# Splitting the last block's first column range into two halves across the final matmuls, adds and stores

A Trainium2 kernel in raw Bass, reviewed for correctness before it was run.

## The reference

~~~python
import numpy as np
import jax
import jax.numpy as jnp
def _softmax(x, axis=-1):
    return jax.nn.softmax(x, axis=axis)
def _gelu(x):
    return jax.nn.gelu(x, approximate=True)
def _silu(x):
    return jax.nn.silu(x)
def _sigmoid(x):
    return jax.nn.sigmoid(x)
def _layernorm(x, axis=-1, eps=1e-05):
    m = jnp.mean(x, axis=axis, keepdims=True)
    v = jnp.var(x, axis=axis, keepdims=True)
    return (x - m) / jnp.sqrt(v + eps)
def _scatter_add(tgt, idx, src, axis=0):
    return tgt.at[idx].add(src)
def _segment_sum(src, seg, n):
    return jax.ops.segment_sum(src, seg, n)
kernel_name = 'mk_adaln_ffn_d1_seqx_r8_59cd53'
def setup_inputs(seed: int=0):
    np.random.seed(seed)
    _w = jnp.asarray
    def _rec_inputs():
        import jax
        import jax.numpy as jnp
        _rk = jax.random.key(seed)
        x = -0.000125 + 0.9999 * jax.random.normal(jax.random.fold_in(_rk, 1), (8, 128, 512), jnp.float32)
        _lenS = 128 - jax.random.randint(jax.random.fold_in(_rk, 7), (8,), 0, max(1, 128 // 4) + 1, jnp.int32)
        _lenS2 = 128 - jax.random.randint(jax.random.fold_in(_rk, 8), (8,), 0, max(1, 128 // 4) + 1, jnp.int32)
        itok_B_0_23 = jax.random.randint(jax.random.fold_in(_rk, 11), (8,), 0, 24, jnp.int32)
        return (x, itok_B_0_23)
    x, itok_B_0_23 = _rec_inputs()
    def _L0_cond_setup():
        import jax, jax.numpy as jnp
        import numpy as np
        R = 16
        ALPHA = 32
        SCALING = ALPHA / R
        SLOTS = 32
        IN_F = 512
        OUT_F = 512
        B, T = (8, 128)
        key = jax.random.key(seed)
        k1, k2, k3, k4, k5, k6 = jax.random.split(key, 6)
        x = jax.random.normal(k1, (B, T, IN_F), dtype=jnp.float32)
        adapter_mapping = jax.random.randint(k2, (B,), 0, SLOTS, dtype=jnp.int32)
        W = jax.random.normal(k3, (OUT_F, IN_F), dtype=jnp.float32) * 0.02
        b = jax.random.normal(k4, (OUT_F,), dtype=jnp.float32) * 0.02
        lora_As = jax.random.normal(k5, (SLOTS, IN_F, R), dtype=jnp.float32) * 0.02
        lora_Bs = jax.random.normal(k6, (SLOTS, R, OUT_F), dtype=jnp.float32) * 0.02
        return {'x': x, 'adapter_mapping': adapter_mapping, 'W': W, 'b': b, 'lora_As': lora_As, 'lora_Bs': lora_Bs}
    _L0_cond_all = _L0_cond_setup()
    _L0_cond_in = {k: v for k, v in _L0_cond_all.items() if k in ('W', 'b', 'lora_As', 'lora_Bs')}
    del _L0_cond_all
    def _L0_ffn_setup():
        import jax, jax.numpy as jnp
        import numpy as np
        NUM_EXPERTS = 8
        TOP_K = 2
        RANK = 16
        LORA_ALPHA = 32
        SCALING = LORA_ALPHA / RANK
        key = jax.random.key(seed)
        ks = jax.random.split(key, 6)
        B, S, D_IN, D_OUT = (4, 256, 512, 512)
        x = jax.random.normal(ks[0], (B, S, D_IN), dtype=jnp.float32)
        W_base = jax.random.normal(ks[1], (D_OUT, D_IN), dtype=jnp.float32) * 0.02
        b_base = jax.random.normal(ks[2], (D_OUT,), dtype=jnp.float32) * 0.02
        W_router = jax.random.normal(ks[3], (NUM_EXPERTS, D_IN), dtype=jnp.float32) * 0.02
        A = jax.random.normal(ks[4], (NUM_EXPERTS, RANK, D_IN), dtype=jnp.float32) * 0.02
        Bm = jax.random.normal(ks[5], (D_OUT, RANK), dtype=jnp.float32) * 0.02
        Bm = jnp.broadcast_to(Bm, (NUM_EXPERTS, D_OUT, RANK)) * jnp.arange(1, NUM_EXPERTS + 1, dtype=jnp.float32)[:, None, None] * 0.2
        return {'x': x, 'W_base': W_base, 'b_base': b_base, 'W_router': W_router, 'A': A, 'B': Bm}
    _L0_ffn_all = _L0_ffn_setup()
    _L0_ffn_in = {k: v for k, v in _L0_ffn_all.items() if k in ('W_base', 'b_base', 'W_router', 'A', 'B')}
    del _L0_ffn_all
    return {'x': x, 'itok_B_0_23': itok_B_0_23, 'L0_cond_W': _L0_cond_in['W'], 'L0_cond_b': _L0_cond_in['b'], 'L0_cond_lora_As': _L0_cond_in['lora_As'], 'L0_cond_lora_Bs': _L0_cond_in['lora_Bs'], 'L0_ffn_W_base': _L0_ffn_in['W_base'], 'L0_ffn_b_base': _L0_ffn_in['b_base'], 'L0_ffn_W_router': _L0_ffn_in['W_router'], 'L0_ffn_A': _L0_ffn_in['A'], 'L0_ffn_B': _L0_ffn_in['B']}
def reference(x, itok_B_0_23, L0_cond_W, L0_cond_b, L0_cond_lora_As, L0_cond_lora_Bs, L0_ffn_W_base, L0_ffn_b_base, L0_ffn_W_router, L0_ffn_A, L0_ffn_B):
    import jax
    import jax.numpy as jnp
    def _L0_cond_ref(x, adapter_mapping, W, b, lora_As, lora_Bs):
        import jax, jax.numpy as jnp
        import numpy as np
        R = 16
        ALPHA = 32
        SCALING = ALPHA / R
        SLOTS = 32
        IN_F = 512
        OUT_F = 512
        B, T = (8, 128)
        base_out = jnp.einsum('bti,oi->bto', x, W) + b
        A = lora_As[adapter_mapping]
        Bm = lora_Bs[adapter_mapping]
        lora_h = jnp.einsum('bti,bir->btr', x, A)
        lora_out = jnp.einsum('btr,bro->bto', lora_h, Bm)
        return base_out + lora_out * SCALING
    def _L0_ffn_ref(x, W_base, b_base, W_router, A, B):
        import jax, jax.numpy as jnp
        import numpy as np
        NUM_EXPERTS = 8
        TOP_K = 2
        RANK = 16
        LORA_ALPHA = 32
        SCALING = LORA_ALPHA / RANK
        bs, seq, d_in = x.shape
        T = bs * seq
        xf = x.reshape(T, d_in)
        base = xf @ W_base.T + b_base
        logits = xf @ W_router.T
        rw, sel = jax.lax.top_k(logits, TOP_K)
        rw = jax.nn.softmax(rw, axis=-1)
        onehot = jax.nn.one_hot(sel, NUM_EXPERTS, dtype=rw.dtype)
        w = jnp.einsum('tk,tke->te', rw, onehot)
        h = jnp.einsum('td,erd->ter', xf, A)
        lora = jnp.einsum('ter,te,eor->to', h, w, B) * SCALING
        return (base + lora).reshape(bs, seq, -1)
    x = x + _L0_ffn_ref(_L0_cond_ref(x, itok_B_0_23, L0_cond_W, L0_cond_b, L0_cond_lora_As, L0_cond_lora_Bs), L0_ffn_W_base, L0_ffn_b_base, L0_ffn_W_router, L0_ffn_A, L0_ffn_B)
    return x
_drawn_inputs = setup_inputs
def setup_inputs(seed=0):
    import zlib
    import numpy as np
    out = dict(_drawn_inputs(seed))
    spreads = {}
    factors = {'L0_cond_b': 5.398, 'L0_ffn_b_base': 2.906, 'L0_ffn_W_router': 2.826, 'L0_ffn_A': 7.18}
    for name, (base, spread) in spreads.items():
        noise = np.random.default_rng([zlib.crc32(name.encode()), seed]).standard_normal(out[name].shape)
        drawn = base * np.exp(spread * noise) if base else spread * noise
        out[name] = jnp.asarray(drawn.astype(out[name].dtype))
    for name, factor in factors.items():
        out[name] = (out[name] * factor).astype(out[name].dtype)
    return out
~~~

## The kernel before

This version passed the check below.

~~~python
from contextlib import ExitStack
import concourse.bass as bass
from concourse import mybir
F32 = mybir.dt.float32
F32R = mybir.dt.float32r
BF16 = mybir.dt.bfloat16
I32 = mybir.dt.int32
U32 = mybir.dt.uint32
ALU = mybir.AluOpType
ACT = mybir.ActivationFunctionType
P = 128
D = 512
KB = D // P
NB = 8
R = 16
NE = 8
SLOTS = 32
IDLE = 28
SCALING = 2.0
WC = D + NE + NE * R
PAIRS = NB // 2
PT = 2 * P
AHEAD = 4
HP = P // 2
CH = D + WC
CB = CH + 4
NT = NE + NE * R
QB = 280
QA = D - QB
WA = NT + QA
COLS = [slice(0, QB), slice(QB, WC)]
W0_PIECES = [slice(D // 2, D), slice(0, D // 2), slice(D, D + QB), slice(D + QB, CB)]
HSTEP = P + R
LROW, HROW, CROW = 2 * R, 4 * R, 6 * R
GK = CROW + 4
AW = R + WA + R
T0 = 512 - P
PARTS = [(b, s) for b in range(NB - 2) for s in range(2)] + [(NB - 2, 1), (NB - 1, 1), (NB - 2, 0), (NB - 1, 0)]
def nth(b, s):
    return PARTS.index((b, s)) + 1
def build(nc, x, xn_in, w, tbl, idx, bbase, bt, out):
    with ExitStack() as ctx:
        def sb(name, shape, dt=F32):
            return ctx.enter_context(nc.sbuf_tensor(name, shape, dt))
        def sem(name):
            return ctx.enter_context(nc.semaphore(name))
        wt = sb("wt", [P, KB, CB])
        xt = sb("xt", [P, PAIRS, KB, PT])
        xn = sb("xn", [P, NB, D])
        ab = sb("ab", [P, NB, 2, KB, R])
        btt = sb("btt", [P, D])
        idx_sb = sb("idx_sb", [1, NB], I32)
        wt_hi = sb("wt_hi", [P, KB, CH], F32R)
        wt_lo = sb("wt_lo", [P, KB, CH], F32R)
        x_hi = sb("x_hi", [P, PAIRS, KB, PT], F32R)
        x_lo = sb("x_lo", [P, PAIRS, KB, PT], F32R)
        as_hl = sb("as_hl", [P, NB, KB, 2, R], F32R)
        bs_hi = sb("bs_hi", [P, KB, NB, R], F32R)
        bs_lo = sb("bs_lo", [P, KB, NB, R], F32R)
        bt_hi = sb("bt_hi", [P, D], F32R)
        bt_lo = sb("bt_lo", [P, D], F32R)
        am = sb("am", [P, KB, 2, AW], F32R)
        bm = sb("bm", [P, KB, 2, QB], F32R)
        g_hl = sb("g_hl", [P, 2, WC], F32R)
        g_st = sb("g_st", [P, PAIRS, WC], F32R)
        bsum = sb("bsum", [P, WC])
        bsum_st = sb("bsum_st", [P, WC], F32R)
        cb_hl = sb("cb_hl", [HP + 1, 2, WC], F32R)
        c_hl, bb_hl = cb_hl[0:1], cb_hl[HP:HP + 1]
        h_stack = sb("h_stack", [P, PAIRS, 2 * HSTEP])
        h_t = sb("h_t", [P, PAIRS, 2, P], F32R)
        top = sb("top", [P, PAIRS, 2, 8])
        top_at = sb("top_at", [P, PAIRS, 2, 8], U32)
        onehot = sb("onehot", [P, PAIRS, 2, 2, NE])
        diff = sb("diff", [P, PAIRS, 2, 2])
        wk = sb("wk", [P, PAIRS, 2, 2])
        whot = sb("whot", [P, PAIRS, 2, 2, NE])
        we = sb("we", [P, PAIRS, 2, NE])
        hw = sb("hw", [P, PAIRS, 2, P])
        hw_flat = hw[:].rearrange("p a t c -> p (a t c)")
        upper, bb = hw_flat[0:HP, 0:WC], hw_flat[HP:HP + 1, 0:WC]
        hw_hi = sb("hw_hi", [P, NB, P], F32R)
        hw_lo = sb("hw_lo", [P, NB, P], F32R)
        ident = sb("ident", [P, P])
        ones = sb("ones", [P, P])
        ones_r = sb("ones_r", [P, P], F32R)
        iota = sb("iota", [P, NE])
        ps = ctx.enter_context(nc.psum_tensor("ps", [P, 8, 512], F32))
        G_BANK, C_BANK = 0, 2
        def first_bank(p):
            return 0 if p % 2 else 4
        def a_bank(b):
            return ps[:, first_bank(b // 2) + b % 2, :]
        def b_bank(b):
            return ps[:, first_bank(b // 2) + 2 + b % 2, :]
        def x_rounded(p, n):
            return 2 * p + n + 1 if p < 2 else 3 + p
        def rt_at(b):
            return 0 if b % 2 else R
        def a_scratch(p):
            n = first_bank(p)
            return ps[:, n:n + 2, T0:]
        def b_scratch(p):
            n = first_bank(p) + 2
            return ps[:, n:n + 2, T0:]
        def across(p, even, odd, width):
            at = first_bank(p) * 512 + even
            step = 512 + odd - even
            flat = ps[:].rearrange("p b c -> p (b c)")
            return flat[:, at:at + 2 * step].rearrange("p (t c) -> p t c", t=2)[:, :, 0:width]
        w0_in = [sem(f"w0_in{n}") for n in range(len(W0_PIECES))]
        w_in = [sem(f"w_in{k}") for k in range(KB)]
        w1_rest_in = sem("w1_rest_in")
        idx_in = sem("idx_in")
        ab_in = sem("ab_in")
        x_in = [sem(f"x_in{p}") for p in range(PAIRS)]
        xn_in_done = [sem(f"xn_in{p}") for p in range(PAIRS)]
        bt_in = sem("bt_in")
        bbase_in = sem("bbase_in")
        const = sem("const")
        id_zero = sem("id_zero")
        ones_rounded = sem("ones_rounded")
        w0_hi_done = sem("w0_hi_done")
        w0_first_done = sem("w0_first_done")
        b0_hi_done = sem("b0_hi_done")
        w1_hi_done = sem("w1_hi_done")
        w_hi_done = sem("w_hi_done")
        wc_hi_done = sem("wc_hi_done")
        w_lo_done = sem("w_lo_done")
        wc_lo_done = sem("wc_lo_done")
        ab_hi_done = sem("ab_hi_done")
        bs_lo_done = sem("bs_lo_done")
        as_lo_done = sem("as_lo_done")
        bt_hi_done = sem("bt_hi_done")
        bt_lo_done = sem("bt_lo_done")
        x_hi_done = sem("x_hi_done")
        x_lo_done = sem("x_lo_done")
        m_done = sem("m_done")
        m_hi_done = sem("m_hi_done")
        m_lo_done = sem("m_lo_done")
        bsum_first = sem("bsum_first")
        bsum_done = sem("bsum_done")
        upper_done = sem("upper_done")
        halves_done = sem("halves_done")
        bsum_hi_done = sem("bsum_hi_done")
        bsum_lo_done = sem("bsum_lo_done")
        g_done = sem("g_done")
        g_hi_done = sem("g_hi_done")
        g_lo_done = sem("g_lo_done")
        bb_hi_done = sem("bb_hi_done")
        bb_lo_done = sem("bb_lo_done")
        c_done = sem("c_done")
        c_hi_done = sem("c_hi_done")
        c_lo_done = sem("c_lo_done")
        gst_in = [sem(f"gst_in{p}") for p in range(PAIRS)]
        cst_in = sem("cst_in")
        as_put = sem("as_put")
        a_done = sem("a_done")
        stack_done = sem("stack_done")
        ht_ps = sem("ht_ps")
        ht_done = sem("ht_done")
        ht_lo_done = sem("ht_lo_done")
        slot_done = sem("slot_done")
        diff_done = sem("diff_done")
        share_done = sem("share_done")
        hw_done = sem("hw_done")
        hwt_ps = sem("hwt_ps")
        hw_hi_done = sem("hw_hi_done")
        hw_lo_done = sem("hw_lo_done")
        dve_step = sem("dve_step")
        f_done = sem("f_done")
        out_ready = sem("out_ready")
        out_written = sem("out_written")
        block = ctx.enter_context(nc.Block())
        @block.sync
        def _(sp):
            for n in (0, 1):
                sp.dma_start(wt[:, 0, W0_PIECES[n]], w[:, 0, W0_PIECES[n]]).then_inc(w0_in[n], 16)
            sp.dma_start(wt[:, 1, D:CB], w[:, 1, D:CB]).then_inc(w_in[1], 16)
            sp.dma_start(wt[:, 1, 0:D], w[:, 1, 0:D]).then_inc(w1_rest_in, 16)
            for k in range(2, KB):
                sp.dma_start(wt[:, k, :], w[:, k, :]).then_inc(w_in[k], 16)
            sp.dma_start(xt[:, 0], x[:, 0]).then_inc(x_in[0], 16)
            sp.wait_ge(idx_in, 16)
            _, slots = nc.values_load_multi_w_load_instructions(
                idx_sb[0:1, :], engines=[mybir.EngineType.SP], min_val=0, max_val=SLOTS - 1)
            for b, slot in enumerate(slots):
                sp.dma_start(ab[:, b].rearrange("p c k r -> p (c k r)"),
                             tbl[bass.ds(slot, 1)].rearrange("s p n -> (s p) n")).then_inc(ab_in, 16)
            sp.dma_start(xt[:, 1], x[:, 1]).then_inc(x_in[1], 16)
            sp.dma_start(btt[:], bt).then_inc(bt_in, 16)
            for p in range(2, PAIRS):
                sp.dma_start(xt[:, p], x[:, p]).then_inc(x_in[p], 16)
            sp.dma_start(bb, bbase).then_inc(bbase_in, 16)
            def spread(row, src):
                sp.dma_start(g_st[row:row + 1, :, :].bitcast(F32),
                             src.bitcast(F32).to_broadcast([1, PAIRS, WC])).then_inc(cst_in, 16)
            sp.wait_ge(bb_hi_done, 1)
            spread(CROW, bb_hl[:, 0:1, :])
            sp.wait_ge(bb_lo_done, 1)
            spread(CROW + 1, bb_hl[:, 1:2, :])
            for p in range(PAIRS):
                rows = slice(2 * R * p, 2 * R * (p + 1))
                if p == 0:
                    sp.wait_ge(g_hi_done, 2)
                sp.dma_start(g_st[0:LROW, p, :].bitcast(F32),
                             g_hl[rows, 0, :].bitcast(F32)).then_inc(gst_in[p], 16)
                sp.dma_start(g_st[HROW:CROW, p, :].bitcast(F32),
                             g_hl[rows, 0, :].bitcast(F32)).then_inc(gst_in[p], 16)
                if p == 0:
                    sp.wait_ge(g_lo_done, 2)
                sp.dma_start(g_st[LROW:HROW, p, :].bitcast(F32),
                             g_hl[rows, 1, :].bitcast(F32)).then_inc(gst_in[p], 16)
                if p == 0:
                    sp.wait_ge(c_hi_done, 2)
                    sp.wait_ge(c_lo_done, 2)
                    for i in range(2):
                        spread(CROW + 2 + i, c_hl[:, i:i + 1, :])
            for p in range(PAIRS):
                sp.dma_start(xn[:, 2 * p:2 * p + 2, :],
                             xn_in[2 * p:2 * p + 2].rearrange("b p c -> p b c")).then_inc(xn_in_done[p], 16)
            for b in range(NB - 2):
                sp.wait_ge(out_ready, nth(b, 1))
                sp.dma_start(out[b], xn[:, b, :]).then_inc(out_written, 16)
            sp.wait_ge(out_ready, nth(NB - 1, 1))
            sp.dma_start(out[NB - 1, :, QB:D], xn[:, NB - 1, QB:D]).then_inc(out_written, 16)
            sp.wait_ge(out_ready, nth(NB - 2, 0))
            sp.dma_start(out[NB - 2], xn[:, NB - 2, :]).then_inc(out_written, 16)
            sp.wait_ge(out_ready, nth(NB - 1, 0))
            sp.dma_start(out[NB - 1, :, 0:QB], xn[:, NB - 1, 0:QB]).then_inc(out_written, 16)
            sp.wait_ge(out_written, 16 * (NB + 1))
        @block.gpsimd
        def _(pool):
            nc.gpsimd.memset(ident[:], 0.0).then_inc(id_zero, 1)
            nc.gpsimd.memset(ones[:], 1.0).then_inc(const, 1)
            nc.gpsimd.memset(h_stack[:], 0.0).then_inc(id_zero, 1)
            pool.wait_ge(id_zero, 2)
            nc.gpsimd.affine_select(out=ident[:], in_=ident[:], compare_op=ALU.not_equal, fill=1.0, base=0,
                                    pattern=[[-1, P]], channel_multiplier=1).then_inc(const, 1)
            for t in range(2):
                nc.gpsimd.memset(h_stack[:, :, t * P + CROW:t * P + GK], 1.0 / SCALING).then_inc(const, 1)
            nc.gpsimd.iota(iota[:], pattern=[[1, NE]], base=0, channel_multiplier=0,
                           allow_small_or_imprecise_dtypes=True).then_inc(const, 1)
            pool.wait_ge(const, 1)
            nc.gpsimd.tensor_copy(ones_r[:], ones[:]).then_inc(ones_rounded, 1)
            def x_split(p, n):
                pool.wait_ge(x_hi_done, x_rounded(p, n))
                k = slice(2 * n, 2 * n + 2)
                nc.gpsimd.tensor_tensor(x_lo[:, p, k, :], xt[:, p, k, :], x_hi[:, p, k, :].bitcast(F32),
                                        ALU.subtract).then_inc(x_lo_done, 1)
            def put_adapter(b):
                if b >= 2:
                    pool.wait_ge(a_done, b - 1)
                at = AW - R if b % 2 else 0
                nc.gpsimd.tensor_copy(am[:, :, :, at:at + R], as_hl[:, b].bitcast(F32)).then_inc(as_put, 1)
            pool.wait_ge(bs_lo_done, 1)
            pool.wait_ge(ab_hi_done, 2)
            nc.gpsimd.tensor_tensor(as_hl[:, :, :, 1, :], ab[:, :, 0], as_hl[:, :, :, 0, :].bitcast(F32),
                                    ALU.subtract).then_inc(as_lo_done, 1)
            pool.wait_ge(as_lo_done, 1)
            put_adapter(0)
            put_adapter(1)
            for p in range(2):
                for n in range(2):
                    x_split(p, n)
            put_adapter(2)
            x_split(2, 0)
            put_adapter(3)
            x_split(2, 1)
            put_adapter(4)
            x_split(3, 0)
            put_adapter(5)
            x_split(3, 1)
            put_adapter(6)
            put_adapter(7)
        @block.scalar
        def _(act):
            def hi(dst, src):
                return nc.scalar.activation(dst, src, ACT.Copy)
            for n in (2, 3):
                act.dma_start(wt[:, 0, W0_PIECES[n]], w[:, 0, W0_PIECES[n]]).then_inc(w0_in[n], 16)
            act.dma_start(idx_sb[:], idx).then_inc(idx_in, 16)
            act.wait_ge(w0_in[0], 16)
            for i in (2, 3):
                c = slice(i * P, (i + 1) * P)
                hi(wt_hi[:, 0, c], wt[:, 0, c]).then_inc(w0_hi_done, 1)
            act.wait_ge(w0_in[3], 16)
            hi(wt_hi[:, 0, D + QB:CH], wt[:, 0, D + QB:CH]).then_inc(wc_hi_done, 1)
            act.wait_ge(w0_in[2], 16)
            nc.scalar.activation(bsum[:], wt[:, 0, D:CH], ACT.Copy,
                                 scale=wt[:, 0, CH:CH + 1]).then_inc(bsum_first, 1)
            def w_high(k):
                act.wait_ge(w_in[k], 16)
                hi(wt_hi[:, k, D:CH], wt[:, k, D:CH]).then_inc(wc_hi_done, 1)
                if k > 1:
                    hi(wt_hi[:, k, 0:D], wt[:, k, 0:D]).then_inc(w_hi_done, 1)
            def x_high(p):
                act.wait_ge(x_in[p], 16)
                step = 2 if p < 2 else KB
                for k in range(0, KB, step):
                    hi(x_hi[:, p, k:k + step, :], xt[:, p, k:k + step, :]).then_inc(x_hi_done, 1)
            w_high(1)
            w_high(2)
            w_high(3)
            x_high(0)
            act.wait_ge(ab_in, 16 * NB)
            hi(bs_hi[:].rearrange("p k b r -> p b k r"), ab[:, :, 1]).then_inc(ab_hi_done, 1)
            hi(as_hl[:, :, :, 0, :], ab[:, :, 0]).then_inc(ab_hi_done, 1)
            for i in range(KB):
                if i == 1:
                    act.wait_ge(halves_done, 1)
                    hi(bsum_st[0:HP], bsum[0:HP]).then_inc(bsum_hi_done, 1)
                act.wait_ge(m_done, i + 1)
                hi(bm[:, i, 0, :], ps[:, 2 * i, 0:QB]).then_inc(m_hi_done, 1)
                hi(am[:, i, 0, R:R + WA], ps[:, 2 * i + 1, 0:WA]).then_inc(m_hi_done, 1)
            act.wait_ge(bbase_in, 16)
            hi(bb_hl[:, 0], bb).then_inc(bb_hi_done, 1)
            x_high(1)
            act.wait_ge(bt_in, 16)
            nc.scalar.activation(bt_hi[:], btt[:], ACT.Copy, scale=SCALING).then_inc(bt_hi_done, 1)
            act.wait_ge(g_done, 1)
            for s, c in enumerate(COLS):
                hi(g_hl[:, 0, c], ps[:, G_BANK + s, 0:c.stop - c.start]).then_inc(g_hi_done, 1)
            act.wait_ge(c_done, 1)
            for s, c in enumerate(COLS):
                hi(c_hl[0:1, 0, c], ps[0:1, C_BANK + s, 0:c.stop - c.start]).then_inc(c_hi_done, 1)
            x_high(2)
            x_high(3)
            def stack_t(p):
                act.wait_ge(ht_ps, p + 1)
                nc.scalar.activation(h_t[0:GK, p], b_scratch(p)[0:GK], ACT.Copy,
                                     scale=SCALING).then_inc(ht_done, 1)
            def shares(p):
                act.wait_ge(diff_done, p + 1)
                nc.scalar.activation(wk[:, p], diff[:, p], ACT.Sigmoid).then_inc(share_done, 1)
            def weighted_hi(p):
                act.wait_ge(hwt_ps, p + 1)
                hi(hw_hi[:, 2 * p:2 * p + 2, :], a_scratch(p)).then_inc(hw_hi_done, 1)
            for p in range(PAIRS):
                stack_t(p)
                shares(p)
                weighted_hi(p)
        @block.vector
        def _(dve):
            steps = [0]
            def link(ins):
                steps[0] += 1
                ins.then_inc(dve_step, 1)
                dve.wait_ge(dve_step, steps[0])
            def lo(dst, src, high):
                return nc.vector.tensor_tensor(dst, src, high.bitcast(F32), ALU.subtract)
            def bias_sum(k):
                if k == 1:
                    dve.wait_ge(bsum_first, 1)
                else:
                    dve.wait_ge(bsum_done, k - 1)
                nc.vector.scalar_tensor_tensor(out=bsum[:], in0=wt[:, k, D:CH], scalar=wt[:, k, CH:CH + 1],
                                               in1=bsum[:], op0=ALU.mult, op1=ALU.add).then_inc(bsum_done, 1)
            b0 = slice(D, D + QB)
            dve.wait_ge(w0_in[2], 16)
            nc.vector.tensor_copy(wt_hi[:, 0, b0], wt[:, 0, b0]).then_inc(b0_hi_done, 1)
            dve.wait_ge(b0_hi_done, 1)
            lo(wt_lo[:, 0, b0], wt[:, 0, b0], wt_hi[:, 0, b0]).then_inc(wc_lo_done, 1)
            dve.wait_ge(w0_in[1], 16)
            nc.vector.tensor_copy(wt_hi[:, 0, 0:D // 2], wt[:, 0, 0:D // 2]).then_inc(w0_first_done, 1)
            dve.wait_ge(wc_hi_done, 1)
            lo(wt_lo[:, 0, D + QB:CH], wt[:, 0, D + QB:CH], wt_hi[:, 0, D + QB:CH]).then_inc(wc_lo_done, 1)
            dve.wait_ge(w0_first_done, 1)
            dve.wait_ge(w0_hi_done, 2)
            lo(wt_lo[:, 0, 0:D], wt[:, 0, 0:D], wt_hi[:, 0, 0:D]).then_inc(w_lo_done, 1)
            for k in range(1, KB):
                if k == 1:
                    dve.wait_ge(w1_rest_in, 16)
                    nc.vector.tensor_copy(wt_hi[:, 1, 0:D], wt[:, 1, 0:D]).then_inc(w1_hi_done, 1)
                dve.wait_ge(wc_hi_done, k + 1)
                lo(wt_lo[:, k, D:CH], wt[:, k, D:CH], wt_hi[:, k, D:CH]).then_inc(wc_lo_done, 1)
                if k == 1:
                    dve.wait_ge(w1_hi_done, 1)
                else:
                    dve.wait_ge(w_hi_done, k - 1)
                lo(wt_lo[:, k, 0:D], wt[:, k, 0:D], wt_hi[:, k, 0:D]).then_inc(w_lo_done, 1)
                if k > 1:
                    bias_sum(k - 1)
            bias_sum(KB - 1)
            dve.wait_ge(bsum_done, KB - 1)
            nc.vector.tensor_copy(upper, bsum[HP:P]).then_inc(upper_done, 1)
            dve.wait_ge(upper_done, 1)
            nc.vector.tensor_tensor(bsum[0:HP], bsum[0:HP], upper, ALU.add).then_inc(halves_done, 1)
            dve.wait_ge(ab_hi_done, 1)
            lo(bs_lo[:].rearrange("p k b r -> p b k r"), ab[:, :, 1],
               bs_hi[:].rearrange("p k b r -> p b k r")).then_inc(bs_lo_done, 1)
            for i in range(KB):
                if i == 1:
                    dve.wait_ge(bsum_hi_done, 1)
                    lo(bsum_st[HP:P], bsum[0:HP], bsum_st[0:HP]).then_inc(bsum_lo_done, 1)
                dve.wait_ge(m_hi_done, 2 * i + 1)
                lo(bm[:, i, 1, :], ps[:, 2 * i, 0:QB], bm[:, i, 0, :]).then_inc(m_lo_done, 1)
                dve.wait_ge(m_hi_done, 2 * i + 2)
                lo(am[:, i, 1, R:R + WA], ps[:, 2 * i + 1, 0:WA], am[:, i, 0, R:R + WA]).then_inc(m_lo_done, 1)
            dve.wait_ge(bb_hi_done, 1)
            lo(bb_hl[:, 1], bb, bb_hl[:, 0]).then_inc(bb_lo_done, 1)
            for s, c in enumerate(COLS):
                dve.wait_ge(g_hi_done, s + 1)
                lo(g_hl[:, 1, c], ps[:, G_BANK + s, 0:c.stop - c.start], g_hl[:, 0, c]).then_inc(g_lo_done, 1)
            for s, c in enumerate(COLS):
                dve.wait_ge(c_hi_done, s + 1)
                lo(c_hl[0:1, 1, c], ps[0:1, C_BANK + s, 0:c.stop - c.start],
                   c_hl[0:1, 0, c]).then_inc(c_lo_done, 1)
            dve.wait_ge(bt_hi_done, 1)
            nc.vector.scalar_tensor_tensor(out=bt_lo[:], in0=btt[:], scalar=SCALING, in1=bt_hi[:].bitcast(F32),
                                           op0=ALU.mult, op1=ALU.subtract).then_inc(bt_lo_done, 1)
            def stack(p):
                copies = h_stack[:, p].rearrange("p (t c) -> p t c", t=2)[:, :, 0:CROW]
                dve.wait_ge(a_done, 2 * p + 2)
                if p == 0:
                    dve.wait_ge(const, 5)
                nc.vector.tensor_copy(
                    copies.rearrange("p t (l c) -> p t l c", l=3)[:, :, :, 0:R],
                    across(p, 0, WA, R)[:, :, None, :].to_broadcast([P, 2, 3, R])).then_inc(stack_done, 1)
            def split(p):
                rows = slice(HROW, CROW)
                dve.wait_ge(ht_done, p + 1)
                nc.vector.scalar_tensor_tensor(
                    out=h_t[rows, p], in0=b_scratch(p)[rows], scalar=SCALING,
                    in1=h_t[rows, p].bitcast(F32), op0=ALU.mult, op1=ALU.subtract).then_inc(ht_lo_done, 1)
            def choose(p):
                logits = [a_bank(2 * p + t)[:, rt_at(t):rt_at(t) + NE] for t in range(2)]
                dve.wait_ge(slot_done, p + 1)
                for t in range(2):
                    link(nc.vector.max(top[:, p, t, :], logits[t]))
                nc.vector.tensor_tensor(diff[:, p], top[:, p, :, 0:2], top[:, p, :, 1::-1],
                                        ALU.subtract).then_inc(diff_done, 1)
                for t in range(2):
                    link(nc.vector.max_index(top_at[:, p, t, :], top[:, p, t, :], logits[t]))
                link(nc.vector.tensor_tensor(
                    onehot[:, p], iota[:, None, None, :].to_broadcast([P, 2, 2, NE]),
                    top_at[:, p, :, 0:2, None].to_broadcast([P, 2, 2, NE]), ALU.is_equal))
            def weigh(p):
                dve.wait_ge(share_done, p + 1)
                link(nc.vector.tensor_tensor(whot[:, p], onehot[:, p],
                                             wk[:, p, :, :, None].to_broadcast([P, 2, 2, NE]), ALU.mult))
                link(nc.vector.tensor_tensor(we[:, p], whot[:, p, :, 0, :], whot[:, p, :, 1, :], ALU.add))
                nc.vector.tensor_tensor(
                    hw[:, p].rearrange("p t (e r) -> p t e r", e=NE),
                    across(p, R + NE, NE, P).rearrange("p t (e r) -> p t e r", e=NE),
                    we[:, p, :, :, None].to_broadcast([P, 2, NE, R]), ALU.mult).then_inc(hw_done, 1)
            def weighted_lo(p):
                dve.wait_ge(hw_hi_done, p + 1)
                lo(hw_lo[:, 2 * p:2 * p + 2, :], a_scratch(p), hw_hi[:, 2 * p:2 * p + 2, :]).then_inc(hw_lo_done, 1)
            def finish(b, s):
                if nth(b, s) % 4 == 1:
                    dve.wait_ge(xn_in_done[b // 2], 16)
                at = rt_at(b) + NT
                c, src = ((slice(0, QB), b_bank(b)[:, 0:QB]), (slice(QB, D), a_bank(b)[:, at:at + QA]))[s]
                dve.wait_ge(f_done, nth(b, s))
                nc.vector.tensor_tensor(xn[:, b, c], src, xn[:, b, c], ALU.add).then_inc(out_ready, 1)
            def finish_block(b):
                finish(b, 0)
                finish(b, 1)
            stack(0)
            split(0)
            choose(0)
            weigh(0)
            stack(1)
            weighted_lo(0)
            split(1)
            choose(1)
            finish_block(0)
            weigh(1)
            finish_block(1)
            weighted_lo(1)
            stack(2)
            finish_block(2)
            split(2)
            finish_block(3)
            choose(2)
            weigh(2)
            stack(3)
            weighted_lo(2)
            split(3)
            choose(3)
            weigh(3)
            finish_block(4)
            weighted_lo(3)
            finish_block(5)
            finish(6, 1)
            finish(7, 1)
            finish(6, 0)
            finish(7, 0)
        @block.tensor
        def _(pe):
            mm = nc.tensor.matmul
            one = nc.const_aps.tensor(1.0, [P, P], BF16)
            for _ in range(IDLE):
                mm(ps[:, 7, 0:P], one, one, start=True, stop=True)
            def m_part(k, i, s, a, c, first=False, last=False):
                cols = COLS[s]
                return mm(ps[:, 2 * i + s, 0:cols.stop - cols.start], a[:, k, i * P:(i + 1) * P],
                          c[:, k, D + cols.start:D + cols.stop], start=first, stop=last)
            pe.wait_ge(b0_hi_done, 1)
            for pair in ((2, 3), (0, 1)):
                if pair[0] == 0:
                    pe.wait_ge(w0_first_done, 1)
                for i in pair:
                    if i >= 2:
                        pe.wait_ge(w0_hi_done, i - 1)
                    m_part(0, i, 0, wt_hi, wt_hi, first=True)
                pe.wait_ge(wc_lo_done, 1)
                for i in pair:
                    m_part(0, i, 0, wt_hi, wt_lo)
            pe.wait_ge(wc_hi_done, 1)
            for i in range(KB):
                m_part(0, i, 1, wt_hi, wt_hi, first=True)
            pe.wait_ge(wc_lo_done, 2)
            for i in range(KB):
                m_part(0, i, 1, wt_hi, wt_lo)
            pe.wait_ge(w_lo_done, 1)
            for s in range(2):
                for i in range(KB):
                    m_part(0, i, s, wt_lo, wt_hi)
            for k in range(1, KB - 1):
                if k == 1:
                    pe.wait_ge(w1_hi_done, 1)
                else:
                    pe.wait_ge(w_hi_done, k - 1)
                pe.wait_ge(wc_hi_done, k + 1)
                for s in range(2):
                    for i in range(KB):
                        m_part(k, i, s, wt_hi, wt_hi)
                pe.wait_ge(wc_lo_done, k + 2)
                for s in range(2):
                    for i in range(KB):
                        m_part(k, i, s, wt_hi, wt_lo)
                pe.wait_ge(w_lo_done, k + 1)
                for s in range(2):
                    for i in range(KB):
                        m_part(k, i, s, wt_lo, wt_hi)
            k = KB - 1
            pe.wait_ge(w_hi_done, KB - 2)
            pe.wait_ge(wc_hi_done, KB)
            pe.wait_ge(wc_lo_done, KB + 1)
            pe.wait_ge(w_lo_done, KB)
            for i in range(KB):
                for s in range(2):
                    m_part(k, i, s, wt_hi, wt_hi)
                    m_part(k, i, s, wt_hi, wt_lo)
                    last = m_part(k, i, s, wt_lo, wt_hi, last=True)
                last.then_inc(m_done, 1)
            pe.wait_ge(ab_hi_done, 1)
            pe.wait_ge(bs_lo_done, 1)
            pe.wait_ge(m_lo_done, 2)
            for s, c in enumerate(COLS):
                for k in range(KB):
                    for n, (a, v) in enumerate(((bs_hi, wt_hi), (bs_hi, wt_lo), (bs_lo, wt_hi))):
                        last = mm(ps[:, G_BANK + s, 0:c.stop - c.start], a[:, k].rearrange("p b r -> p (b r)"),
                                  v[:, k, D + c.start:D + c.stop],
                                  start=(k == 0 and n == 0), stop=(k == KB - 1 and n == 2))
            last.then_inc(g_done, 1)
            pe.wait_ge(ones_rounded, 1)
            pe.wait_ge(bsum_hi_done, 1)
            pe.wait_ge(bsum_lo_done, 1)
            pe.wait_ge(m_lo_done, 4)
            for s, c in enumerate(COLS):
                last = mm(ps[:, C_BANK + s, 0:c.stop - c.start], ones_r[:], bsum_st[:, c], start=True, stop=True)
            last.then_inc(c_done, 1)
            def routed(b, rows=range(KB)):
                if b == 0:
                    pe.wait_ge(m_lo_done, 2 * KB)
                if b == 2:
                    pe.wait_ge(g_lo_done, 2)
                if rows[0] == 0:
                    if b % 2 == 0:
                        pe.wait_ge(x_hi_done, x_rounded(b // 2, 1))
                        pe.wait_ge(x_lo_done, b + 2)
                    if b >= AHEAD:
                        pe.wait_ge(out_ready, nth(b - AHEAD, 1))
                    pe.wait_ge(as_put, b + 1)
                at = R if b % 2 else 0
                p, tok = b // 2, slice((b % 2) * P, (b % 2 + 1) * P)
                for i in rows:
                    for n, (v, level) in enumerate(((x_hi, 0), (x_hi, 1), (x_lo, 0))):
                        last = mm(a_bank(b)[:, 0:R + WA], v[:, p, i, tok], am[:, i, level, at:at + R + WA],
                                  start=(i == 0 and n == 0), stop=False, skip_group_check=True)
                if rows[-1] == KB - 1:
                    last.then_inc(a_done, 1)
            def plain(b, rows=range(KB)):
                pe.wait_ge(ht_lo_done, b // 2 + 1)
                p, tok = b // 2, slice((b % 2) * P, (b % 2 + 1) * P)
                for i in rows:
                    for n, (v, level) in enumerate(((x_hi, 0), (x_hi, 1), (x_lo, 0))):
                        mm(b_bank(b)[:, 0:QB], v[:, p, i, tok], bm[:, i, level, :],
                           start=(i == 0 and n == 0), stop=False, skip_group_check=True)
            def stack_transpose(p):
                if p == 0:
                    pe.wait_ge(const, 2)
                if p == 1:
                    pe.wait_ge(c_lo_done, 2)
                pe.wait_ge(stack_done, p + 1)
                for t in range(2):
                    last = mm(b_bank(2 * p + t)[0:GK, T0:], h_stack[:, p, t * P:t * P + GK], ident[:],
                              is_transpose=True, start=True, stop=True, skip_group_check=True)
                last.then_inc(ht_ps, 1)
            def slots_routed(p):
                if p == 0:
                    pe.wait_ge(cst_in, 64)
                pe.wait_ge(ht_lo_done, p + 1)
                pe.wait_ge(gst_in[p], 48)
                for t in range(2):
                    at = rt_at(t)
                    last = mm(a_bank(2 * p + t)[:, at:at + WA], h_t[0:GK, p, t, :], g_st[0:GK, p, QB:WC],
                              start=False, stop=False, skip_group_check=True)
                last.then_inc(slot_done, 1)
            def slots_plain(b):
                mm(b_bank(b)[:, 0:QB], h_t[0:GK, b // 2, b % 2, :], g_st[0:GK, b // 2, 0:QB],
                   start=False, stop=False, skip_group_check=True)
            def weighted_transpose(p):
                pe.wait_ge(hw_done, p + 1)
                for t in range(2):
                    last = mm(a_bank(2 * p + t)[:, T0:], hw[:, p, t, :], ident[:],
                              is_transpose=True, start=False, stop=False, skip_group_check=True)
                last.then_inc(hwt_ps, 1)
            def experts(b, s):
                if b == 0 and s == 0:
                    pe.wait_ge(bt_hi_done, 1)
                    pe.wait_ge(bt_lo_done, 1)
                pe.wait_ge(hw_lo_done, b // 2 + 1)
                at = rt_at(b) + NT
                dst, c = ((b_bank(b)[:, 0:QB], slice(0, QB)), (a_bank(b)[:, at:at + QA], slice(QB, D)))[s]
                for n, (v, m) in enumerate(((hw_hi, bt_hi), (hw_hi, bt_lo), (hw_lo, bt_hi))):
                    last = mm(dst, v[:, b, :], m[:, c], start=False, stop=(n == 2), skip_group_check=True)
                last.then_inc(f_done, 1)
            def experts_block(b):
                experts(b, 0)
                experts(b, 1)
            routed(0)
            routed(1)
            routed(2, range(0, 2))
            stack_transpose(0)
            routed(2, range(2, KB))
            slots_routed(0)
            routed(3)
            plain(0)
            weighted_transpose(0)
            stack_transpose(1)
            plain(1)
            slots_plain(0)
            slots_plain(1)
            slots_routed(1)
            experts_block(0)
            experts_block(1)
            plain(2)
            plain(3)
            slots_plain(2)
            slots_plain(3)
            routed(4)
            weighted_transpose(1)
            routed(5)
            experts_block(2)
            stack_transpose(2)
            experts_block(3)
            routed(6, range(0, 2))
            slots_routed(2)
            routed(6, range(2, KB))
            routed(7)
            weighted_transpose(2)
            plain(4, range(0, 1))
            stack_transpose(3)
            plain(4, range(1, KB))
            plain(5, range(0, 1))
            slots_routed(3)
            plain(5, range(1, KB))
            slots_plain(4)
            slots_plain(5)
            experts_block(4)
            experts_block(5)
            weighted_transpose(3)
            plain(6)
            experts(6, 1)
            experts(7, 1)
            slots_plain(6)
            experts(6, 0)
            plain(7)
            slots_plain(7)
            experts(7, 0)
def kernel(**inputs):
    import numpy as np
    import concourse.bacc as bacc
    from concourse.bass_utils import run_bass_kernel_spmd
    def a(name):
        return np.asarray(inputs[name])
    def blocks(m):
        return m.reshape(m.shape[0] // P, P, m.shape[1]).transpose(1, 0, 2)
    x = a("x").reshape(PAIRS, PT, KB, P).transpose(3, 0, 2, 1)
    wb, b_base = a("L0_ffn_W_base"), a("L0_ffn_b_base")
    wc = np.concatenate([wb[:QB], a("L0_ffn_W_router"), a("L0_ffn_A").reshape(NE * R, D), wb[QB:]])
    bias = np.repeat(a("L0_cond_b").reshape(KB, P).T[:, :, None], CB - CH, axis=2)
    w = np.concatenate([blocks(a("L0_cond_W")), blocks(wc.T), bias], axis=2)
    by_slot = [m.reshape(SLOTS, KB, P, R).transpose(0, 2, 1, 3).reshape(SLOTS, P, KB * R)
               for m in (a("L0_cond_lora_As"), a("L0_cond_lora_Bs").transpose(0, 2, 1))]
    arrays = {
        "x_t": x,
        "x_n": a("x"),
        "w_chunks": w,
        "adapters": np.concatenate(by_slot, axis=2),
        "slots": a("itok_B_0_23").reshape(1, NB),
        "b_base": np.concatenate([b_base[:QB], np.zeros(NT, b_base.dtype), b_base[QB:]]).reshape(1, WC),
        "b_t": a("L0_ffn_B").transpose(0, 2, 1).reshape(NE * R, D),
    }
    arrays = {k: np.ascontiguousarray(v) for k, v in arrays.items()}
    nc = bacc.Bacc("TRN2", target_bir_lowering=False, num_devices=1)
    args = [nc.dram_tensor(k, v.shape, mybir.dt.from_np(v.dtype), kind="ExternalInput").ap()
            for k, v in arrays.items()]
    args.append(nc.dram_tensor("out_n", (NB, P, D), F32, kind="ExternalOutput").ap())
    build(nc, *args)
    got = run_bass_kernel_spmd(nc, [arrays], core_ids=[0]).results[0]["out_n"]
    return np.asarray(got)
~~~

## The change

The end of the kernel is a serial chain: the last block's plain matmuls, then its slot and expert terms, then one vector add over 280 columns, then one store. The change cuts those columns of block 7 into two halves of `TAIL = QB // 2` = 140. The first three contraction chunks stay full width. The fourth chunk, the slot term and the expert term then run per half, so the first half can be added to the residual and stored while TensorE completes the second. A part `(NB - 1, 2)` at the end of `PARTS` carries the new semaphore counts, and `part_cols` gives TensorE and VectorE the same column ranges.

~~~diff
--- before.py
+++ after.py
@@ -34,11 +34,18 @@
 LROW, HROW, CROW = 2 * R, 4 * R, 6 * R
 GK = CROW + 4
 AW = R + WA + R
 T0 = 512 - P
-PARTS = [(b, s) for b in range(NB - 2) for s in range(2)] + [(NB - 2, 1), (NB - 1, 1), (NB - 2, 0), (NB - 1, 0)]
+PARTS = [(b, s) for b in range(NB - 2) for s in range(2)] + [(NB - 2, 1), (NB - 1, 1), (NB - 2, 0), (NB - 1, 0), (NB - 1, 2)]
+TAIL = QB // 2
 def nth(b, s):
     return PARTS.index((b, s)) + 1
+def part_cols(b, s):
+    if s == 1:
+        return slice(QB, D)
+    if s == 2:
+        return slice(TAIL, QB)
+    return slice(0, TAIL if b == NB - 1 else QB)
 def build(nc, x, xn_in, w, tbl, idx, bbase, bt, out):
     with ExitStack() as ctx:
         def sb(name, shape, dt=F32):
             return ctx.enter_context(nc.sbuf_tensor(name, shape, dt))
@@ -226,10 +233,12 @@
             sp.dma_start(out[NB - 1, :, QB:D], xn[:, NB - 1, QB:D]).then_inc(out_written, 16)
             sp.wait_ge(out_ready, nth(NB - 2, 0))
             sp.dma_start(out[NB - 2], xn[:, NB - 2, :]).then_inc(out_written, 16)
             sp.wait_ge(out_ready, nth(NB - 1, 0))
-            sp.dma_start(out[NB - 1, :, 0:QB], xn[:, NB - 1, 0:QB]).then_inc(out_written, 16)
-            sp.wait_ge(out_written, 16 * (NB + 1))
+            sp.dma_start(out[NB - 1, :, 0:TAIL], xn[:, NB - 1, 0:TAIL]).then_inc(out_written, 16)
+            sp.wait_ge(out_ready, nth(NB - 1, 2))
+            sp.dma_start(out[NB - 1, :, TAIL:QB], xn[:, NB - 1, TAIL:QB]).then_inc(out_written, 16)
+            sp.wait_ge(out_written, 16 * (NB + 2))
         @block.gpsimd
         def _(pool):
             nc.gpsimd.memset(ident[:], 0.0).then_inc(id_zero, 1)
             nc.gpsimd.memset(ones[:], 1.0).then_inc(const, 1)
@@ -447,12 +456,13 @@
             def weighted_lo(p):
                 dve.wait_ge(hw_hi_done, p + 1)
                 lo(hw_lo[:, 2 * p:2 * p + 2, :], a_scratch(p), hw_hi[:, 2 * p:2 * p + 2, :]).then_inc(hw_lo_done, 1)
             def finish(b, s):
-                if nth(b, s) % 4 == 1:
+                if s < 2 and nth(b, s) % 4 == 1:
                     dve.wait_ge(xn_in_done[b // 2], 16)
                 at = rt_at(b) + NT
-                c, src = ((slice(0, QB), b_bank(b)[:, 0:QB]), (slice(QB, D), a_bank(b)[:, at:at + QA]))[s]
+                c = part_cols(b, s)
+                src = a_bank(b)[:, at:at + QA] if s == 1 else b_bank(b)[:, c]
                 dve.wait_ge(f_done, nth(b, s))
                 nc.vector.tensor_tensor(xn[:, b, c], src, xn[:, b, c], ALU.add).then_inc(out_ready, 1)
             def finish_block(b):
                 finish(b, 0)
@@ -486,8 +496,9 @@
             finish(6, 1)
             finish(7, 1)
             finish(6, 0)
             finish(7, 0)
+            finish(7, 2)
         @block.tensor
         def _(pe):
             mm = nc.tensor.matmul
             one = nc.const_aps.tensor(1.0, [P, P], BF16)
@@ -582,14 +593,14 @@
                         last = mm(a_bank(b)[:, 0:R + WA], v[:, p, i, tok], am[:, i, level, at:at + R + WA],
                                   start=(i == 0 and n == 0), stop=False, skip_group_check=True)
                 if rows[-1] == KB - 1:
                     last.then_inc(a_done, 1)
-            def plain(b, rows=range(KB)):
+            def plain(b, rows=range(KB), c=slice(0, QB)):
                 pe.wait_ge(ht_lo_done, b // 2 + 1)
                 p, tok = b // 2, slice((b % 2) * P, (b % 2 + 1) * P)
                 for i in rows:
                     for n, (v, level) in enumerate(((x_hi, 0), (x_hi, 1), (x_lo, 0))):
-                        mm(b_bank(b)[:, 0:QB], v[:, p, i, tok], bm[:, i, level, :],
+                        mm(b_bank(b)[:, c], v[:, p, i, tok], bm[:, i, level, c],
                            start=(i == 0 and n == 0), stop=False, skip_group_check=True)
             def stack_transpose(p):
                 if p == 0:
                     pe.wait_ge(const, 2)
@@ -609,10 +620,10 @@
                     at = rt_at(t)
                     last = mm(a_bank(2 * p + t)[:, at:at + WA], h_t[0:GK, p, t, :], g_st[0:GK, p, QB:WC],
                               start=False, stop=False, skip_group_check=True)
                 last.then_inc(slot_done, 1)
-            def slots_plain(b):
-                mm(b_bank(b)[:, 0:QB], h_t[0:GK, b // 2, b % 2, :], g_st[0:GK, b // 2, 0:QB],
+            def slots_plain(b, c=slice(0, QB)):
+                mm(b_bank(b)[:, c], h_t[0:GK, b // 2, b % 2, :], g_st[0:GK, b // 2, c],
                    start=False, stop=False, skip_group_check=True)
             def weighted_transpose(p):
                 pe.wait_ge(hw_done, p + 1)
                 for t in range(2):
@@ -624,9 +635,10 @@
                     pe.wait_ge(bt_hi_done, 1)
                     pe.wait_ge(bt_lo_done, 1)
                 pe.wait_ge(hw_lo_done, b // 2 + 1)
                 at = rt_at(b) + NT
-                dst, c = ((b_bank(b)[:, 0:QB], slice(0, QB)), (a_bank(b)[:, at:at + QA], slice(QB, D)))[s]
+                c = part_cols(b, s)
+                dst = a_bank(b)[:, at:at + QA] if s == 1 else b_bank(b)[:, c]
                 for n, (v, m) in enumerate(((hw_hi, bt_hi), (hw_hi, bt_lo), (hw_lo, bt_hi))):
                     last = mm(dst, v[:, b, :], m[:, c], start=False, stop=(n == 2), skip_group_check=True)
                 last.then_inc(f_done, 1)
             def experts_block(b):
@@ -678,11 +690,13 @@
             experts(6, 1)
             experts(7, 1)
             slots_plain(6)
             experts(6, 0)
-            plain(7)
-            slots_plain(7)
-            experts(7, 0)
+            plain(7, range(0, KB - 1))
+            for s in (0, 2):
+                plain(7, range(KB - 1, KB), part_cols(7, s))
+                slots_plain(7, part_cols(7, s))
+                experts(7, s)
 def kernel(**inputs):
     import numpy as np
     import concourse.bacc as bacc
     from concourse.bass_utils import run_bass_kernel_spmd
~~~

## The check

The check is the build for the chip, then a run in the instruction-level simulator with its race detector on. The run must end, and the outputs must be finite and agree with the reference within bounds. The ways it can end:

A. it passes
B. a data race: two accesses to the same memory (SBUF, PSUM or DRAM) that nothing orders, a PSUM bank conflict among them
C. a semaphore race: a wait that different increments can meet, or an increment or clear that is not ordered with a wait and can change what the wait sees
D. deadlock or hang: instructions wait on each other for ever, whether the build finds the cycle, the simulator stops, or the run times out
E. NaN or inf turns up in an output or on the way
F. wrong values: finite, but they differ from the reference by more than the check allows
G. a read of memory that was never written or still holds another tile's data, or an access out of bounds
H. the build refuses the kernel: no space, an operand or instruction that the hardware rules do not allow, or a check of the builder such as low-precision accumulation
I. the chip stops the program with an error

## The review, before the run

**Semaphore counts.** `PARTS` now has 17 entries: 12 for blocks 0 to 5, then (6,1)=13, (7,1)=14, (6,0)=15, (7,0)=16 and (7,2)=17. TensorE calls `experts` in that order, and VectorE calls `finish` in the same order. Each `f_done` and `out_ready` wait therefore names the right increment.

Stores on `out_written`: six from the loop, then block 7 from QB, block 6, and block 7's two halves. That makes 10, and `16 * (NB + 2)` is 160. No wait is unreachable.

**xn load wait.** `nth(7, 2) % 4 == 1` would hold for 17, but `s < 2` skips it. The wait for pair 3 was already made at part 13. Safe.

**Columns and shapes.** `part_cols(7, 0)` is 0:140, `part_cols(7, 2)` is 140:280, and `part_cols(7, 1)` is 280:512. They cover the row once. `bm[:, i, level, c]`, `g_st[0:GK, b // 2, c]`, `m[:, c]` and `b_bank(b)[:, c]` all use the same coordinates. For b < 7 the old slices are reproduced. The widths are even, and expert matmuls of 232 columns already ran, so 140 is no new kind of width.

**Accumulation.** `plain(7, range(0, KB - 1))` starts the full 280 columns at i=0, n=0. The i=3 calls have `start=False`, so they add onto written columns. Nothing sets `start` again in this bank, so no bits are cleared between the halves. `stop=True` on the first half does not touch the second, and `skip_group_check=True` is kept. The sums are complete.

**SBUF.** The store of `xn[:, 7, 0:140]` overlaps the add into columns 140:280. The bytes are disjoint, as with the earlier store of QB:D. Safe.

**PSUM banks, the place that deserves the least trust.** `first_bank(3)` is 0, so `b_bank(7)` is bank 3, and both halves lie in it. `experts(7, 0)` ends with `last.then_inc(f_done, 1)`, which takes `f_done` to 16. VectorE passes `dve.wait_ge(f_done, nth(b, s))` and reads bank 3, columns 0:140, on all 128 partitions.

TensorE goes straight on to `plain(7, range(KB - 1, KB), part_cols(7, 2))`, `slots_plain` and `experts(7, 2)`. These are three, one and three matmuls, all writing bank 3, columns 140:280, on the same partitions.

The waits in that stretch are `ht_lo_done` 4 and `hw_lo_done` 4, both met long before. TensorE never waits for `out_ready` 16. Nothing orders the VectorE read against the seven writes. They begin right after the increment that releases the read, so they overlap in time as well.

The Trainium skill's PSUM page says that a TensorE write and a VectorE read of one bank and quadrant collide even at disjoint columns. It says the chip does not arbitrate.

The old code kept clear of this everywhere checked:
- `experts(b, 0)` and `experts(b, 1)` go to different banks, so `finish(b, 0)` reads one while TensorE writes another.
- `routed` on a reused bank waits for `out_ready`.
- `plain` waits for `ht_lo_done` before writing over the scratch columns that `split` reads.
- The old tail read bank 2 for (6,0) while bank 3 was written, and read bank 3 only after its last matmul.

The passing version is thus no evidence that same-bank overlap is tolerated. The residual doubt is whether the detector works by bank or only by bytes. By bytes alone the halves are disjoint and the run would pass with right values.

A repair would put the second half in a bank that no engine is reading, or make TensorE wait for `out_ready` 16 before the second half. The latter gives up the overlap.

Chances: A 22%, B 70%, C 1%, D 1%, E 1%, F 2%, G 1%, H 1%, I 1%.

Forecast: B

## The result

The version failed with a data race.

~~~text
PsumBankConflict: PSUM bank conflict (core 0): DVE READ(ps) and the earlier PE WRITE(ps) both use PSUM bank 3, partitions 0-31, and nothing orders them: the earlier instruction is PE instruction #429 and engine DVE is only synchronized with PE instructions through #422. Two engines may not access one 2048-byte PSUM bank within the same 32-partition quadrant at the same time, reads included and whether or not their bytes overlap (here partitions 0-127 on PE and 0-127 on DVE): the bank is one single-ported RAM per partition and the hardware does not arbitrate. On trn2 the NEFF runs to completion and NRT reports TRAINIUM_NC_ERROR_TYPE_PSUM_COLLISION (NRT_EXEC_COMPLETED_WITH_ERR, code 1004), a colliding read can return corrupted data and a colliding Activation or DVE write is mostly dropped; measured for every pairing of a PE write, an Activation read or write and a DVE read or write in one block, clean across quadrants and across banks. Order the two with a semaphore wait, or put them on different banks. (neuron-cc's scheduler fences such pairs, in a pass concourse does not run; Tile serializes the accesses to each PSUM bank.)
Prior Instruction I-1089 :  PE Matmult out=[dt.float32@ps_set+1676:[[4096, 128], [1, 140]]] in=[dt.float32r@bt_hi_set+140:[[512, 128], [1, 140]], dt.float32r@hw_lo_set+896:[[1024, 128], [1, 128]]] start_tensor_calc=False stop_tensor_calc=True tile_size=(128, 128) tile_position=(0, 0)  update:S[f_done]++1
Current Instruction I-555 : DVE TensorTensor wait:S[f_done]>=16 out=[dt.float32@xn_set+3584:[[4096, 128], [1, 140]]] in=[dt.float32@ps_set+1536:[[4096, 128], [1, 140]], dt.float32@xn_set+3584:[[4096, 128], [1, 140]]] op=AluOpType.add  update:S[out_ready]++1
~~~

## The repair

A later version passed the same check. Against the failing version:

~~~diff
--- before.py
+++ after.py
@@ -35,16 +35,11 @@
 GK = CROW + 4
 AW = R + WA + R
 T0 = 512 - P
-PARTS = [(b, s) for b in range(NB - 2) for s in range(2)] + [(NB - 2, 1), (NB - 1, 1), (NB - 2, 0), (NB - 1, 0), (NB - 1, 2)]
-TAIL = QB // 2
+PARTS = [(b, s) for b in range(NB - 2) for s in range(2)] + [(NB - 2, 1), (NB - 1, 1), (NB - 2, 0), (NB - 1, 0)]
+PARTS += [(NB - 1, 2), (NB - 1, 3)]
+TAILS = {2: slice(0, QB // 2), 3: slice(QB // 2, QB)}
 def nth(b, s):
     return PARTS.index((b, s)) + 1
-def part_cols(b, s):
-    if s == 1:
-        return slice(QB, D)
-    if s == 2:
-        return slice(TAIL, QB)
-    return slice(0, TAIL if b == NB - 1 else QB)
 def build(nc, x, xn_in, w, tbl, idx, bbase, bt, out):
     with ExitStack() as ctx:
         def sb(name, shape, dt=F32):
@@ -100,6 +95,8 @@
             return ps[:, first_bank(b // 2) + b % 2, :]
         def b_bank(b):
             return ps[:, first_bank(b // 2) + 2 + b % 2, :]
+        def tail_bank(s):
+            return b_bank(NB - 4 + s - 2)
         def x_rounded(p, n):
             return 2 * p + n + 1 if p < 2 else 3 + p
         def rt_at(b):
@@ -233,10 +230,9 @@
             sp.dma_start(out[NB - 1, :, QB:D], xn[:, NB - 1, QB:D]).then_inc(out_written, 16)
             sp.wait_ge(out_ready, nth(NB - 2, 0))
             sp.dma_start(out[NB - 2], xn[:, NB - 2, :]).then_inc(out_written, 16)
-            sp.wait_ge(out_ready, nth(NB - 1, 0))
-            sp.dma_start(out[NB - 1, :, 0:TAIL], xn[:, NB - 1, 0:TAIL]).then_inc(out_written, 16)
-            sp.wait_ge(out_ready, nth(NB - 1, 2))
-            sp.dma_start(out[NB - 1, :, TAIL:QB], xn[:, NB - 1, TAIL:QB]).then_inc(out_written, 16)
+            for s, c in TAILS.items():
+                sp.wait_ge(out_ready, nth(NB - 1, s))
+                sp.dma_start(out[NB - 1, :, c], xn[:, NB - 1, c]).then_inc(out_written, 16)
             sp.wait_ge(out_written, 16 * (NB + 2))
         @block.gpsimd
         def _(pool):
@@ -457,11 +453,10 @@
                 dve.wait_ge(hw_hi_done, p + 1)
                 lo(hw_lo[:, 2 * p:2 * p + 2, :], a_scratch(p), hw_hi[:, 2 * p:2 * p + 2, :]).then_inc(hw_lo_done, 1)
             def finish(b, s):
-                if s < 2 and nth(b, s) % 4 == 1:
+                if nth(b, s) % 4 == 1:
                     dve.wait_ge(xn_in_done[b // 2], 16)
                 at = rt_at(b) + NT
-                c = part_cols(b, s)
-                src = a_bank(b)[:, at:at + QA] if s == 1 else b_bank(b)[:, c]
+                c, src = ((slice(0, QB), b_bank(b)[:, 0:QB]), (slice(QB, D), a_bank(b)[:, at:at + QA]))[s]
                 dve.wait_ge(f_done, nth(b, s))
                 nc.vector.tensor_tensor(xn[:, b, c], src, xn[:, b, c], ALU.add).then_inc(out_ready, 1)
             def finish_block(b):
@@ -497,7 +492,10 @@
             finish(7, 1)
             finish(6, 0)
             finish(7, 0)
-            finish(7, 2)
+            dve.wait_ge(out_ready, nth(7, 0))
+            for s, c in TAILS.items():
+                dve.wait_ge(f_done, nth(7, s))
+                nc.vector.tensor_tensor(xn[:, 7, c], tail_bank(s)[:, c], xn[:, 7, c], ALU.add).then_inc(out_ready, 1)
         @block.tensor
         def _(pe):
             mm = nc.tensor.matmul
@@ -594,13 +592,16 @@
                                   start=(i == 0 and n == 0), stop=False, skip_group_check=True)
                 if rows[-1] == KB - 1:
                     last.then_inc(a_done, 1)
-            def plain(b, rows=range(KB), c=slice(0, QB)):
+            def plain(b, rows=range(KB), last=False):
                 pe.wait_ge(ht_lo_done, b // 2 + 1)
                 p, tok = b // 2, slice((b % 2) * P, (b % 2 + 1) * P)
                 for i in rows:
                     for n, (v, level) in enumerate(((x_hi, 0), (x_hi, 1), (x_lo, 0))):
-                        mm(b_bank(b)[:, c], v[:, p, i, tok], bm[:, i, level, c],
-                           start=(i == 0 and n == 0), stop=False, skip_group_check=True)
+                        product = mm(b_bank(b)[:, 0:QB], v[:, p, i, tok], bm[:, i, level, :],
+                                     start=(i == 0 and n == 0), stop=(last and i == rows[-1] and n == 2),
+                                     skip_group_check=True)
+                if last:
+                    product.then_inc(f_done, 1)
             def stack_transpose(p):
                 if p == 0:
                     pe.wait_ge(const, 2)
@@ -621,8 +622,8 @@
                     last = mm(a_bank(2 * p + t)[:, at:at + WA], h_t[0:GK, p, t, :], g_st[0:GK, p, QB:WC],
                               start=False, stop=False, skip_group_check=True)
                 last.then_inc(slot_done, 1)
-            def slots_plain(b, c=slice(0, QB)):
-                mm(b_bank(b)[:, c], h_t[0:GK, b // 2, b % 2, :], g_st[0:GK, b // 2, c],
+            def slots_plain(b):
+                mm(b_bank(b)[:, 0:QB], h_t[0:GK, b // 2, b % 2, :], g_st[0:GK, b // 2, 0:QB],
                    start=False, stop=False, skip_group_check=True)
             def weighted_transpose(p):
                 pe.wait_ge(hw_done, p + 1)
@@ -636,8 +637,7 @@
                     pe.wait_ge(bt_lo_done, 1)
                 pe.wait_ge(hw_lo_done, b // 2 + 1)
                 at = rt_at(b) + NT
-                c = part_cols(b, s)
-                dst = a_bank(b)[:, at:at + QA] if s == 1 else b_bank(b)[:, c]
+                dst, c = ((b_bank(b)[:, 0:QB], slice(0, QB)), (a_bank(b)[:, at:at + QA], slice(QB, D)))[s]
                 for n, (v, m) in enumerate(((hw_hi, bt_hi), (hw_hi, bt_lo), (hw_lo, bt_hi))):
                     last = mm(dst, v[:, b, :], m[:, c], start=False, stop=(n == 2), skip_group_check=True)
                 last.then_inc(f_done, 1)
@@ -691,11 +691,18 @@
             experts(7, 1)
             slots_plain(6)
             experts(6, 0)
-            plain(7, range(0, KB - 1))
-            for s in (0, 2):
-                plain(7, range(KB - 1, KB), part_cols(7, s))
-                slots_plain(7, part_cols(7, s))
-                experts(7, s)
+            plain(7, range(0, KB - 1), last=True)
+            pe.wait_ge(out_ready, nth(5, 0))
+            for s, c in TAILS.items():
+                for n, (v, level) in enumerate(((x_hi, 0), (x_hi, 1), (x_lo, 0))):
+                    mm(tail_bank(s)[:, c], v[:, 3, KB - 1, P:PT], bm[:, KB - 1, level, c],
+                       start=(n == 0), stop=False, skip_group_check=True)
+                mm(tail_bank(s)[:, c], h_t[0:GK, 3, 1, :], g_st[0:GK, 3, c],
+                   start=False, stop=False, skip_group_check=True)
+                for n, (v, m) in enumerate(((hw_hi, bt_hi), (hw_hi, bt_lo), (hw_lo, bt_hi))):
+                    last = mm(tail_bank(s)[:, c], v[:, 7, :], m[:, c],
+                              start=False, stop=(n == 2), skip_group_check=True)
+                last.then_inc(f_done, 1)
 def kernel(**inputs):
     import numpy as np
     import concourse.bacc as bacc
~~~

## Which parts matter

Each of these was run through the same check:

- only the part of the repair at lines 597 to 597 (from `def plain(b, rows=range(KB), c=slice(0, QB)):`) of the failing version: was refused by the build ("IndexError: slice (Some(280), Some(648), None) for dimension 1 is out of range [0, 512] for [128, 512] /   line 728, in kernel: build(nc, *args) /   line 501, in build: @block.tensor")
- the repair without its part at lines 602 to 625 (from `mm(b_bank(b)[:, c], v[:, p, i, tok], bm[:, i, level, c],`) of the failing version: was refused by the build ("IndexError: slice (Some(280), Some(648), None) for dimension 1 is out of range [0, 512] for [128, 512] /   line 732, in kernel: build(nc, *args) /   line 499, in build: @block.tensor")

## Why

The fault is in the last loop of the TensorE block:

```
for s in (0, 2):
    plain(7, range(KB - 1, KB), part_cols(7, s))
    slots_plain(7, part_cols(7, s))
    experts(7, s)
```

Both trips write `b_bank(7)`. `first_bank(3)` is 0, so that is bank 0 + 2 + 1 = 3. The first trip fills columns 0:140, and `last.then_inc(f_done, 1)` brings `f_done` to 16. That releases `finish(7, 0)`, which reads bank 3, columns 0:140, on 128 partitions. The second trip writes columns 140:280 of the same bank with 3 + 1 + 3 = 7 matmuls. Its only waits are `ht_lo_done` and `hw_lo_done` at 4, and the first trip has already passed both. No wait of TensorE refers to the read.

The message fits number by number. The PE write is at `ps_set+1676`, which is 3 × 512 + 140, and takes `hw_lo_set+896`, which is 7 × 128. It is therefore the last expert matmul of the second half. The DVE instruction reads `ps_set+1536`, the start of bank 3, and waits for `f_done` >= 16. DVE is synchronized through PE #422 and the conflicting write is #429, seven later, which matches the count above. The bytes are disjoint; the conflict is over the bank.

The repair moves the halves out of bank 3. `tail_bank(s)` returns `b_bank(4)` for s = 2 and `b_bank(5)` for s = 3, which are banks 6 and 7. For block 7, bank 3 now holds only chunks 0 to 2. `plain(7, range(0, KB - 1), last=True)` raises `f_done` to 16, and nothing writes that bank afterwards. When DVE reads bank 6 for the first half, TensorE writes bank 7. This is a cure, because no shared bank is left.

Three supporting lines carry it:
- `pe.wait_ge(out_ready, nth(5, 0))` waits for 11, so the reads `finish(4, 0)` and `finish(5, 0)` of banks 6 and 7 are over before they are reused.
- `start=(n == 0)` opens a new accumulation in each tail bank; the partial sum of bank 3 reaches the result through `xn`.
- `dve.wait_ge(out_ready, nth(7, 0))` orders the add of that partial sum before the tail adds that read `xn` again.

The loop over `TAILS` in the SP block, the extra `PARTS` entry, the removal of `part_cols` and the restored bodies of `finish`, `experts` and `slots_plain` only fit names and counts to the new shape. The ten stores and the final count of 160 are the same.

The two partial runs do not test the race. Both leave `plain` with a body that uses `c` but without the parameter `c`. The name then falls to the `c` of the `COLS` loops in the TensorE block, whose last value is `slice(QB, WC)`, 280 to 648. That is the slice in the IndexError on a `[128, 512]` bank. They show only that signature and body must change together.

A smaller alternative is `pe.wait_ge(out_ready, nth(7, 0))` before the second half of the failing version: not run. It would order the seven writes after the read, but TensorE would no longer work during that add. Whether either form is faster than the kernel before is not shown.

## On a chip

It would do harm where the read and the writes overlap in time, which is likely since TensorE continues straight after the increment that releases the read. The Trainium skill's PSUM page reports that a TensorE write and a VectorE read of one bank and quadrant, disjoint columns included, raise the collision error with status 1004, and that the colliding read mostly gets wrong data. This kernel itself was not shown on a chip.

## The review in hindsight

The review named the bank, the two engines, the semaphore value 16 and the seven later writes, and chose the right letter. The deciding step was "Nothing orders the VectorE read against the seven writes", reached by listing the waits of the second half and by treating a bank, not a byte range, as the thing to protect.

One supporting line is inexact: "`plain` waits for `ht_lo_done` before writing over the scratch columns that `split` reads". `T0` is 512 - 128 = 384, so the scratch is columns 384:512, while `plain` writes 0:280. The columns do not meet. Read correctly, that wait is a better argument than the one made: the passing code orders these two accesses of one bank although their bytes are disjoint.

The doubt it left open, whether the detector goes by bank or by bytes, is answered by the message: "reads included and whether or not their bytes overlap".

## What to carry to other kernels

When a PSUM result is split so that one engine drains the first part while TensorE computes the second, check in which bank each part lies. Disjoint columns of one bank in the same 32-partition quadrant still need an order between the engines. A semaphore raised after the first part orders the read after that part only; the writes that follow need a wait of their own, or another bank or quadrant. If another bank is taken, check that its earlier readers are waited for.
